# A change to a kernel

A Trainium2 kernel in raw Bass. Each change is traced through the code before it is run; then its result is given, and at the end why.

## The inputs

From the reference program:

~~~python
kernel_name = 'mk_xattn_seq_d4_seqx_r4_88f8f2'
~~~

The reference program's inputs, by name, type and shape:

~~~text
x: float32 [32, 128, 1024]
ctx_4096: float32 [32, 128, 1024]
mask_Bx1x4096_ff1: float32 [32, 1, 1024]
L0_xattn_W_in: float32 [384, 128]
L0_xattn_b_in: float32 [384]
L0_xattn_W_out: float32 [128, 128]
L0_xattn_b_out: float32 [128]
L1_xattn_Wq: float32 [1024, 1024]
L1_xattn_Aq: float32 [1024, 16]
L1_xattn_Bq: float32 [16, 1024]
L1_xattn_Wk: float32 [1024, 256]
L1_xattn_Ak: float32 [1024, 16]
L1_xattn_Bk: float32 [16, 256]
L1_xattn_Wv: float32 [1024, 256]
L1_xattn_Av: float32 [1024, 16]
L1_xattn_Bv: float32 [16, 256]
L1_xattn_Wo: float32 [1024, 1024]
L1_xattn_Ao: float32 [1024, 16]
L1_xattn_Bo: float32 [16, 1024]
L2_xattn_W_in: float32 [384, 128]
L2_xattn_b_in: float32 [384]
L2_xattn_W_out: float32 [128, 128]
L2_xattn_b_out: float32 [128]
L3_xattn_W1: float32 [6, 6]
L3_xattn_g1: float32 [6]
L3_xattn_b1: float32 [6]
L3_xattn_W2: float32 [3, 6]
L3_xattn_g2: float32 [3]
L3_xattn_b2: float32 [3]
L3_xattn_W3: float32 [1, 3]
L3_xattn_g3: float32 [1]
L3_xattn_b3: float32 [1]
~~~

## The kernel

This version passes the check below. Parts that the changes do not touch are left out, as marked.

~~~python
import numpy as np
import concourse.bass as bass
from concourse import mybir
from contextlib import ExitStack
B, C, T = 32, 128, 1024
H0, CHUNK = 8, 64
D0 = C // H0
NH, NKV = 32, 8
HD = T // NH
R = 16
LORA = 32.0 / 16.0
KNN = 30
EPS = 1e-5
NEG = -1.0e9
TINY = 1e-20
P = 128
NT = T // P
KC = T // P
# ... lines 19 to 32 stand in the diff
            return stack.enter_context(nc.sbuf_tensor(name, shape, dt))
        def sem(name):
# ... lines 35 to 43 stand in the diff
        Wk = arena[:, o:o + KC * 256].rearrange("p (k n) -> p k n", k=KC); o += KC * 256
# ... lines 45 to 52 stand in the diff
        V2flat = reg[:, 2 * T:4 * T].rearrange("p (c e d) -> p c e d", e=2, d=D0)
        hT = reg[:, 2 * T:3 * T].rearrange("p (k n) -> p k n", k=KC)
        V1 = reg[:, 3 * T:3 * T + 256]
        kexp = sb("kexp", [P, 2048])
        OT = sb("OT", [P, T])
        ctxT = sb("ctxT", [P, NT, P])
        S = [sb(f"S{n}", [P, T]) for n in range(2)]
        ET = sb("ET", [P, T])
        rel = OT[:, 0:3 * PAIRS].rearrange("p (a n) -> p a n", a=3)
        tmp = [w[:, 2 * PAIRS * n:2 * PAIRS * (n + 1)].rearrange("p (a n) -> p a n", a=2)
               for w, n in ((S[0], 0), (S[0], 1), (S[1], 0), (S[1], 1), (X1, 0))]
        pd = [sb(f"pd{n}", [P, T]) for n in range(2)]
        gbuf = [sb(f"gbuf{n}", [P, KNN, ROW]) for n in range(2)]
        mb = sb("mb", [P, 512])
        maskT = sb("maskT", [P, T])
        m8 = sb("m8", [P, 8 * ROUNDS])
        idx = sb("idx", [P, NT, 8 * ROUNDS], u32)
        idxp = sb("idxp", [P, 2, NT, KNN], u32)
        crd = sb("crd", [P, NT, KNN, 4])
        own = sb("own", [P, NT, 4])
        sph = sb("sph", [P, 3, PAIRS])
        WL = [sb(f"WL{n}", [P, 4 * P]) for n in range(2)]
        bL = sb("bL", [P, 2, 4])
        bqs = sb("bqs", [P, 2])
        bof = sb("bof", [P, 2])
        con = sb("con", [P, consts.shape[1]])
# ... lines 79 to 84 left out
        eps = con[:, 270:271]
        ones_row = con[0:1, 271:399]
        mean_w = con[:, 399:527]
        xxcol = sb("xxcol", [P, NT])
        mx = sb("mx", [P, 16])
        sm = sb("sm", [P, 16])
        bst = sb("bst", [P, 2, 6])
# ... lines 92 to 98 stand in the diff
        loraB = gbuf[1][0:R, :, :].rearrange("p a b -> p (a b)")[:, 1024:3584]
        def pb(name, n):
            return stack.enter_context(nc.psum_tensor(name, [P, 512 * n], f32))
        SC = [pb("SCA", 2), pb("SCB", 2)]
        TP = pb("TP", 2)
        PD = pb("PD", 1)
        MISC = pb("MISC", 1)
        w_ld, lora_ps, lora_done, bo_ps, prep_done = (sem(n) for n in (
            "w_ld", "lora_ps", "lora_done", "bo_ps", "prep_done"))
        ctx_ld, x_ld, mask_ld, x3_st, table_st, sph_st = (sem(n) for n in (
            "ctx_ld", "x_ld", "mask_ld", "x3_st", "table_st", "sph_st"))
        rows_in = [sem(f"rows_in{n}") for n in range(2)]
        rows_st = [sem(f"rows_st{n}") for n in range(2)]
        ctxT_ready, xx_ready, pd_ready, q_ready, k_ready, v_ready, v1_ready, hT_ready = (sem(n) for n in (
            "ctxT_ready", "xx_ready", "pd_ready", "q_ready", "k_ready", "v_ready", "v1_ready", "hT_ready"))
        scores_ready, probsT_ready, av_ready, oproj_ready, x3T_ready = (sem(n) for n in (
            "scores_ready", "probsT_ready", "av_ready", "oproj_ready", "x3T_ready"))
        sq_done, xx_evac, ctxT_evac, pd_evac, q_evac, k_evac, v1_evac, hT_evac = (sem(n) for n in (
            "sq_done", "xx_evac", "ctxT_evac", "pd_evac", "q_evac", "k_evac", "v1_evac", "hT_evac"))
        kexp_done, exp_done, et_evac, ot_evac, std_done, tab_done, sqrt_done, atan_done = (sem(n) for n in (
            "kexp_done", "exp_done", "et_evac", "ot_evac", "std_done", "tab_done", "sqrt_done", "atan_done"))
        dve_step, v2_evac, front_done, probs_done, topk_done, oproj_used, xl_done, var_done = (sem(n) for n in (
            "dve_step", "v2_evac", "front_done", "probs_done", "topk_done", "oproj_used", "xl_done", "var_done"))
# ... lines 122 to 155 stand in the diff
            A(tmp[0][:, :, :], tmp[0][:, :, :], ACT.Sqrt).then_inc(sqrt_done, 1)
            act.wait_ge(atan_in, i + 1)
            A(tmp[2][:, :, :], tmp[2][:, :, :], ACT.Arctan).then_inc(atan_done, 1)
        ROUNDS_AT = (1, 1, 1, 1, 1, 1, 1, 1, 0, 1, 1, 0)
        DIST_AT = {0: (2, 0), 1: (2, 1), 4: (4, 1), 5: (5, 0), 6: (5, 1), 7: (6, 0), 8: (7, 1)}
        NORMS_AT = {9: 0, 10: 1, 11: 2}
        BLK = stack.enter_context(nc.Block())
        waited = sem("waited")
        def settle(eng):
            eng.sem_inc(waited, 1)
        WCHUNKS = [(W, kc, w) for W, w in ((Wq, T), (Wk, NKV * HD), (Wv, NKV * HD), (Wo, T)) for kc in range(KC)]
# ... lines 167 to 171 left out
        def _(sp):
            for W, d in ((Wq, wq), (Wk, wk), (Wv, wv), (Wo, wo)):
                sp.dma_start(W, d.rearrange("(k p) n -> p k n", p=P)).then_inc(w_ld, 16)
            for n in range(4):
                sp.dma_start((loraA[:, 1024 * n:1024 * n + 1024] if n < 3 else loraO), at[n, :, :]).then_inc(w_ld, 16)
            for (lo, hi), d in (((0, 1024), bq), ((1024, 1280), bk), ((1280, 1536), bv), ((1536, 2560), bo)):
                sp.dma_start(loraB[:, lo:hi], d).then_inc(w_ld, 16)
            for n in range(2):
                sp.dma_start(WL[n][:, 0:384], w_in[n, :, :]).then_inc(w_ld, 16)
            sp.dma_start(WL[0][:, 384:512], w_out[0, :, :]).then_inc(w_ld, 16)
            sp.dma_start(WL[1][:, 384:512], w_out[1, :, :]).then_inc(w_ld, 16)
            sp.dma_start(bL[:, :, :], b_qkv).then_inc(w_ld, 16)
# ... lines 184 to 207 stand in the diff
                        sp.wait_ge(agg_ready, i * NT + NBUF)
                        sp.dma_start(X0[:, :], x3_dram[i, :, :]).then_inc(x3_ld, 16)
                    sp.wait_ge(agg_ready, i * NT + t + 1)
                    sp.dma_start(rbuf[t % NBUF].rearrange("p k r -> p (k r)"),
                                 rows_dram[t][i, :, :]).then_inc(rows_ld[t % NBUF], 16)
            sp.wait_ge(out_st, 16 * (NB + 1))
        @BLK.gpsimd
        def _(pool):
            nc.gpsimd.memset(crd[:, :, :, :], 0.0).then_inc(crd_done, 1)
            for n in range(2):
                pool.sem_inc(rows_st[n], 16)
            pool.wait_ge(prep_done, 1)
            nc.gpsimd.memset(gbuf[1][:, :, C:ROW], 0.0).then_inc(crd_done, 1)
            pool.wait_ge(crd_done, 2)
            pool.sem_inc(crd_done, NT)
            with pool.Fori(0, NB // 2) as pair:
                for odd in range(2):
# ... lines 225 to 227 left out
                    for t in range(NT):
# ... lines 229 to 231 left out
                        settle(pool)
                        for k in range(KNN):
                            nc.gpsimd.indirect_dma_start(
                                gbuf[n][:, k, :], None, table[odd],
                                bass.IndirectOffsetOnAxis(ap=idxp[:, odd, t, k:k + 1], axis=0)).then_inc(rows_in[n], 16)
                            if k == COPY_AFTER:
                                if t == 0:
                                    pool.wait_ge(rows_st[1], i * (16 * NT // 2) + 16)
                                else:
                                    pool.wait_ge(rows_in[1 - n], i * (NT // 2 * KNN * 16) + (t + 1) // 2 * KNN * 16)
# ... lines 242 to 244 left out
                                nc.gpsimd.tensor_copy(crd[:, (t - 1) % NT, :, :],
                                                      gbuf[1 - n][:, :, C:ROW]).then_inc(crd_done, 1)
            pool.wait_ge(rows_in[1], NB * NT // 2 * KNN * 16)
            settle(pool)
            nc.gpsimd.tensor_copy(crd[:, NT - 1, :, :], gbuf[1][:, :, C:ROW]).then_inc(crd_done, 1)
        @BLK.tensor
        def _(pe):
            mm = nc.tensor.matmul
# ... lines 253 to 264 left out
            def norms(b, part):
# ... lines 266 to 275 left out
            def distance(b, t, h):
# ... lines 277 to 281 left out
                mm(PD[:, :], ones_row, xxrow[0:1, h * 512:(h + 1) * 512], start=False, stop=True).then_inc(pd_ready, 1)
# ... lines 283 to 286 left out
            with pe.Fori(0, NB) as i:
                def groups(l, scores, values):
# ... lines 289 to 393 left out
                def scores1(g):
                    score_bank(1, g)
                    for b in range(2):
                        c = 2 * g + b
                        last = mm(SC[g % 2][:, b * 512:(b + 1) * 512], q_sb[:, c * P:(c + 1) * P],
                                  kexp[:, (c // 4) * 512:(c // 4 + 1) * 512], start=True, stop=True)
                    last.then_inc(scores_ready, 1)
                def values1(g):
                    for b in range(2):
                        c = 2 * g + b
                        for j in range(4):
                            h = c // 4 * 4 + j
                            last = mm(MISC[32 * j:32 * j + 32, b * P:(b + 1) * P], V1[:, h * HD:(h + 1) * HD],
                                      ET[:, b * 512 + j * P:b * 512 + (j + 1) * P], start=True, stop=True)
                    last.then_inc(av_ready, 1)
                groups(1, scores1, values1)
                for h in range(2):
                    for c in range(KC):
                        last = mm(SC[0][:, h * 512:(h + 1) * 512], OT[:, c * P:(c + 1) * P],
                                  Wo[:, c, h * 512:(h + 1) * 512], start=(c == 0), stop=(c == KC - 1))
                last.then_inc(oproj_ready, 1)
                chunk_attention(2)
                for h in range(2):
                    distance(i + 1, 0, h)
                pe.wait_ge(xl_done, i * 3 + 3)
                for t in range(NT):
# ... lines 420 to 429 stand in the diff
                    pe.wait_ge(weighted, i * NT + t + 1)
                    pe.wait_ge(agg_used, i * NT + t + 1)
                    for k in range(KNN - FOLD):
                        mm(SC[t % 2][:, 0:P], rbuf[t % NBUF][:, k, 0:C], ident, start=(k == 0), stop=False)
                    if t == 0:
                        pe.wait_ge(x3_ld, i * 16 + 16)
                    mm(SC[t % 2][:, 0:P], ident, X0[:, t * P:(t + 1) * P], start=False, stop=True)\
                        .then_inc(agg_ready, 1)
        @BLK.scalar
        def _(act):
            A = nc.scalar.activation
            act.sem_inc(x3_st, 16)
            act.sem_inc(table_st, 16)
            act.wait_ge(w_ld, N_WLD)
            for n in range(2):
                A(bqs[:, n:n + 1], bL[:, n, 0:1], ACT.Copy, scale=0.25)
            act.dma_start(ctx[:, :], ctx_in[0, :, :]).then_inc(ctx_ld, 16)
            def norms(b, part):
                act.wait_ge(xx_ready, b * 3 + part + 1)
                if part < 2:
                    A(xxrow[0:1, part * 512:(part + 1) * 512], PD[0:1, :], ACT.Copy).then_inc(xx_evac, 1)
                else:
                    A(xxcol[:, :], PD[:, 0:NT], ACT.Copy).then_inc(xx_evac, 1)
                    act.wait_ge(xx_evac, b * 3 + 3)
            def distance(b, t, h):
# ... lines 455 to 457 left out
                A(pd[t % 2][:, h * 512:(h + 1) * 512], PD[:, :], ACT.Identity,
                  bias=xxcol[:, t:t + 1], scale=2.0).then_inc(pd_evac, 1)
            act.wait_ge(ctx_ld, 16)
            A(X0[:, :], ctx[:, :], ACT.Square).then_inc(sq_done, 1)
# ... lines 462 to 465 left out
            with act.Fori(0, NB // 2) as pair:
                for odd in range(2):
                    i = pair * 2 + odd
                    def groups(l, expand, scale):
                        for g in range(4):
# ... lines 471 to 476 left out
                            A(S[g % 2][:, :], S[g % 2][:, :], ACT.Exp, scale=scale).then_inc(exp_done, 1)
                            if n in DIST_AT:
                                distance(i, *DIST_AT[n])
                            if n == 8:
                                act.dma_start(ctx[:, :], ctx_in[(i + 1) % NB, :, :]).then_inc(ctx_ld, 16)
                            if n == 9:
                                act.wait_ge(ctx_ld, i * 16 + 32)
                                act.wait_ge(pd_evac, i * 16 + 16)
                                A(X0[:, :], ctx[:, :], ACT.Square).then_inc(sq_done, 1)
# ... lines 486 to 488 left out
                            A(ET[:, :], TP[:, :], ACT.Copy).then_inc(et_evac, 1)
                            act.wait_ge(av_ready, i * 12 + n + 1)
                            A(OT[:, g * 256:(g + 1) * 256], MISC[:, 0:256], ACT.Copy).then_inc(ot_evac, 1)
                    def chunk_attention(l):
                        b = l // 2
                        act.wait_ge(k_ready, i * 3 + l + 1)
                        A(kT, SC[1][:, :], ACT.Identity, bias=bL[:, b, 1:2]).then_inc(k_evac, 1)
                        distance(i, *((6, 1) if l else (1, 0)))
                        act.wait_ge(k_evac, i * 3 + l + 1)
                        def expand(g):
                            for h in range(H0):
                                last = A(kexp[:, h * 256:(h + 1) * 256], kT[:, g * 256:(g + 1) * 256], ACT.Copy,
                                         scale=headmask[:, h:h + 1])
                            last.then_inc(kexp_done, 1)
                        expand(0)
                        for half in range(2):
# ... lines 505 to 510 left out
                            if half == 0:
                                act.wait_ge(q_ready, i * 3 + l + 1)
                                A(q_sb, SC[0][:, :], ACT.Identity, bias=bqs[:, b:b + 1], scale=0.25).then_inc(q_evac, 1)
                        distance(i, *((7, 0) if l else (1, 1)))
                        if l == 0:
                            act.wait_ge(x3_st, i * 16 + 16)
                            act.dma_start(X0[:, :], x_in[i, :, :]).then_inc(x_ld, 16)
                            act.wait_ge(ctxT_ready, i + 1)
                            act.wait_ge(own_saved, i + 1)
                            A(ctxT[:, :, :].rearrange("p t c -> p (t c)"), TP[:, :], ACT.Copy).then_inc(ctxT_evac, 1)
# ... lines 521 to 527 left out
                        A(std[:, :], mv[:, 1:2], ACT.Sqrt, bias=eps).then_inc(std_done, 1)
                    mrow = mask_in[i, :, :]
                    halves = mrow.rearrange("a (c h k) -> a c h k", h=2, k=CHUNK)
                    for h in range(2):
                        act.dma_start(mb[64 * h:64 * h + 64, :].rearrange("p (c k) -> p c k", k=CHUNK),
                                      halves[0, :, h, :].partition_broadcast(64)).then_inc(mask_ld, 16)
                    act.dma_start(maskT[:, :], mrow[0, :].partition_broadcast(P)).then_inc(mask_ld, 16)
                    chunk_attention(0)
                    act.wait_ge(k_ready, i * 3 + 2)
                    halves = kexp.rearrange("p (c j t) -> p c j t", c=4, j=4)[:, 0:2, :, :]
                    for j in range(4):
                        last = A(halves[:, :, j, :], SC[1][:, 0:256].rearrange("p (c t) -> p c t", c=2), ACT.Copy,
                                 scale=quadmask[:, j:j + 1])
                    last.then_inc(k_evac, 1)
                    act.wait_ge(v1_ready, i + 1)
                    A(V1, MISC[:, 0:256], ACT.Copy).then_inc(v1_evac, 1)
                    distance(i, 3, 1)
                    act.wait_ge(hT_ready, i + 1)
                    A(hT.rearrange("p k n -> p (k n)"), TP[:, :], ACT.Copy).then_inc(hT_evac, 1)
                    act.wait_ge(q_ready, i * 3 + 2)
                    A(q_sb, SC[0][:, :], ACT.Copy).then_inc(q_evac, 1)
                    distance(i, 4, 0)
                    act.wait_ge(k_evac, i * 3 + 2)
                    def expand1(g):
                        act.sem_inc(kexp_done, 1)
                    expand1(0)
                    groups(1, expand1, float(HD) ** -0.5)
# ... lines 555 to 557 left out
                    act.dma_start(x3_dram[i, :, :], X0[:, :]).then_inc(x3_st, 16)
                    act.wait_ge(table_st, i * 16 + 16)
                    act.wait_ge(x3T_ready, i + 1)
                    A(tab[:, :, 0:C], TP[:, :].rearrange("p (t c) -> p t c", t=NT), ACT.Copy).then_inc(tab_done, 1)
                    A(tab[:, :, C:ROW], ctxT[:, :, 0:4], ACT.Copy).then_inc(tab_done, 1)
                    act.wait_ge(tab_done, i * 2 + 2)
# ... lines 564 to 600 stand in the diff
                act.wait_ge(out_st, i * 16 + 16)
                for t in range(NT):
                    act.wait_ge(agg_ready, i * NT + t + 1 + NBUF)
                    A(X1[:, t * P:(t + 1) * P], SC[t % 2][:, 0:P], ACT.Copy).then_inc(agg_used, 1)
                act.wait_ge(agg_used, i * NT + NT + 2)
                act.dma_start(out[i, :, :], X1[:, :]).then_inc(out_st, 16)
        @BLK.vector
        def _(dve):
            V = nc.vector
            dve.sem_inc(sph_done, 1)
# ... lines 611 to 613 left out
            for n, (W, kc, w) in enumerate(WCHUNKS):
                dve.wait_ge(lora_ps, n + 1)
                V.scalar_tensor_tensor(W[:, kc, :], SC[n % 2][:, 0:w], LORA, W[:, kc, :],
                                       ALU.mult, ALU.add).then_inc(lora_done, 1)
            dve.wait_ge(lora_done, len(WCHUNKS))
            dve.wait_ge(bo_ps, 1)
            V.tensor_tensor(bof[:, :], MISC[:, 0:2], bL[:, :, 3], ALU.add).then_inc(prep_done, 1)
            dve.wait_ge(prep_done, 1)
            def relative(i):
                dve.wait_ge(crd_done, i * NT + 3)
                for c in range(3):
                    last = V.tensor_tensor(rel[:, c, :].rearrange("p (t k) -> p t k", t=NT), crd[:, :, :, c],
                                           own[:, :, c].unsqueeze(2).broadcast_to([P, NT, KNN]), ALU.subtract)
# ... lines 627 to 630 left out
            def spherical(i, step):
# ... lines 632 to 639 left out
                dve.wait_ge(sph_st, i * 16 + 16)
# ... lines 641 to 651 left out
                V.tensor_tensor(num[:, :, :], num[:, :, :], r_xy[:, :, :], ALU.mult).then_inc(atan_in, 1)
# ... lines 653 to 667 left out
                dve.sem_inc(sph_done, 1)
            dve.sem_inc(sph_st, 16)
            with dve.Fori(0, NB) as i:
                chain = [0]
                def step(ins):
                    chain[0] += 1
                    ins.then_inc(dve_step, 1)
                    dve.wait_ge(dve_step, i * DVE_STEPS + chain[0])
# ... lines 676 to 691 left out
                def groups(l, front, keys):
                    for g in range(4):
# ... lines 694 to 703 left out
                        rows = T // keys
# ... lines 705 to 709 left out
                def chunk_attention(l, x_res, y):
                    b = l // 2
                    def front(g, s):
                        rows = s[:, :].rearrange("p (b h k) -> p b h k", b=2, h=H0)
                        bias = mb[:, g * 128:(g + 1) * 128].rearrange("p (b k) -> p b k", b=2)
# ... lines 715 to 726 left out
                    if l:
                        dve.wait_ge(topk_done, i * NT + NT)
                        V.tensor_copy(idxp[:, i % 2, :, :], idx[:, :, 0:KNN]).then_inc(idxp_done, 1)
# ... lines 730 to 740 left out
                    V.bn_aggr(mv[:, :], bst[:, :, :].rearrange("p a b -> p (a b)")).then_inc(var_done, 1)
# ... lines 742 to 754 left out
                def front1(g, s):
                    sc = SC[g % 2][:, :].rearrange("p (r k) -> p r k", k=P)
                    step(V.reduce_max(mx[:, 0:8], sc, AX.X))
                    V.tensor_tensor(s[:, :].rearrange("p (r k) -> p r k", k=P), sc,
                                    mx[:, 0:8].unsqueeze(2).broadcast_to([P, 8, P]), ALU.subtract)\
                        .then_inc(front_done, 1)
                groups(1, front1, P)
# ... lines 762 to 764 left out
                V.tensor_tensor(X1[:, :], SC[0][:, :], X1[:, :], ALU.add).then_inc(xl_done, 1)
                dve.wait_ge(xl_done, i * 3 + 2)
                dve.sem_inc(oproj_used, 1)
                for _ in range(4):
                    search_round()
                chunk_attention(2, X1, X0)
# ... lines 771 to 773 left out
            def step_tail(ins):
                tail[0] += 1
                ins.then_inc(dve_step, 1)
                dve.wait_ge(dve_step, NB * DVE_STEPS + tail[0])
            relative(NB)
            spherical(NB, step_tail)
# ... lines 780 to 883 stand in the diff
                    V.tensor_tensor(b[:, 0:FOLD, 0:C], b[:, 0:FOLD, 0:C], b[:, KNN - FOLD:KNN, 0:C],
                                    ALU.add).then_inc(weighted, 1)
def constants():
    p = np.arange(P)
    c = np.zeros((P, 528), np.float32)
    c[:, 0:128] = np.eye(P)
    c[:, 128:256] = (p[:, None] // 64) == (p[None, :] // D0) % 2
    c[:, 256:264] = (p[:, None] // D0) == np.arange(H0)[None, :]
    c[:, 264:268] = (p[:, None] // HD) == np.arange(4)[None, :]
    c[:, 268] = -0.5
    c[:, 269] = -1.0
    c[:, 270] = EPS
# ... lines 896 to 901 stand in the diff
    heads = np.arange(T).reshape(2, 4, NH // NKV, HD).transpose(0, 2, 1, 3).reshape(-1)
    bias = np.stack([np.concatenate([g(f"L{l}_xattn_b_in").reshape(3, C), g(f"L{l}_xattn_b_out").reshape(1, C)])
                     for l in (0, 2)])
    return {
        "x": t(g("x")), "ctx": t(g("ctx_4096")), "mask": t(g("mask_Bx1x4096_ff1")),
        "w_in": t(np.stack([g(f"L{l}_xattn_W_in").T for l in (0, 2)])),
        "b_qkv": t(bias.transpose(2, 0, 1)),
        "w_out": t(np.stack([g(f"L{l}_xattn_W_out").T for l in (0, 2)])),
# ... lines 910 to 916 stand in the diff
    import concourse.bacc as bacc
    from concourse.bass_utils import run_bass_kernel_spmd
    nc = bacc.Bacc("TRN2", target_bir_lowering=False, num_devices=1)
    arrays = layout(inputs)
    aps = [nc.dram_tensor(f"in_{n}", a.shape, mybir.dt.from_np(a.dtype), kind="ExternalInput").ap()
           for n, a in arrays.items()]
    out = nc.dram_tensor("out", (B, C, T), mybir.dt.float32, kind="ExternalOutput").ap()
# ... lines 924 to 926 left out
~~~

## The check

Each version is built for the chip and then run in the instruction-level simulator with its race detector on. The run must end, and the outputs must be finite and agree with the reference within bounds. A version can fail by a data race, a semaphore race, a deadlock, NaN or inf, wrong values, a read of memory that it has not written, or a refusal by the build. The simulator fills memory that was never written with NaN and refuses most reads of bytes that still belong to an earlier tile.

## Change 1, to the kernel above

~~~diff
--- before.py
+++ after.py
@@ -19,14 +19,21 @@
 ROW = C + 4
 ROUNDS = 4
 PAIRS = NT * KNN
+PIECES, PW = 5, PAIRS // 5
 FOLD = 7
 COPY_AFTER = 8
 DVE_STEPS = 125
 def program(nc, x_in, ctx_in, mask_in, w_in, b_qkv, w_out, wq, wk, wv, wo, at, bq, bk, bv, bo,
-            mlp_w, consts, out, NB=B):
+            mlp_k, consts, out, NB=B):
     f32, u32 = mybir.dt.float32, mybir.dt.uint32
     ALU, ACT, AX = mybir.AluOpType, mybir.ActivationFunctionType, mybir.AxisListType
     TOTAL = NB * PAIRS
+    BATCHES = NB // min(8, NB)
+    G = PIECES * NB // BATCHES
+    GR = 3 * G
+    COLS = BATCHES * P * PW
+    CW = 512
+    NCH = COLS // CW
     stack = ExitStack()
     with stack:
         def sb(name, shape, dt=f32):
@@ -35,9 +42,10 @@
             return stack.enter_context(nc.semaphore(name))
         table = [nc.dram_tensor(f"gather_table{n}", [T, ROW], f32).ap() for n in range(2)]
         x3_dram = nc.dram_tensor("x3_scratch", [NB, P, T], f32).ap()
-        sph_dram = nc.dram_tensor("sph_scratch", [NB + 2, P, 3, PAIRS], f32).ap()
+        sph_dram = nc.dram_tensor("sph_scratch", [3, PIECES, NB, P, PW], f32).ap()
+        h3_dram = nc.dram_tensor("logit_scratch", [PIECES, NB, P, PW], f32).ap()
         rows_dram = [nc.dram_tensor(f"neighbour_rows{t}", [NB, P, KNN * ROW], f32).ap() for t in range(NT)]
-        arena = sb("arena", [P, 3 * B * PAIRS])
+        arena = sb("arena", [P, 3 * B * PAIRS + 2 * T])
         o = 0
         Wq = arena[:, o:o + KC * T].rearrange("p (k n) -> p k n", k=KC); o += KC * T
         Wo = arena[:, o:o + KC * T].rearrange("p (k n) -> p k n", k=KC); o += KC * T
@@ -45,8 +53,9 @@
         Wv = arena[:, o:o + KC * 256].rearrange("p (k n) -> p k n", k=KC); o += KC * 256
         tab = arena[:, o:o + NT * ROW].rearrange("p (t r) -> p t r", t=NT); o += NT * ROW
         xxrow = arena[:, o:o + T]; o += T
-        ctx = sb("ctx", [P, T])
-        X0 = sb("X0", [P, T])
+        o = 3 * B * PAIRS
+        ctx = arena[:, o:o + T]
+        X0 = arena[:, o + T:o + 2 * T]
         X1 = sb("X1", [P, T])
         reg = sb("reg", [P, 4 * T])
         q_sb, kT, V2 = reg[:, 0:T], reg[:, T:2 * T], reg[:, 2 * T:4 * T].rearrange("p (c n) -> p c n", c=16)
@@ -92,7 +101,7 @@
         mv = sb("mv", [P, 2])
         std = sb("std", [P, 1])
         rstd = sb("rstd", [P, 1])
-        small = sb("small", [P, 180])
+        small = sb("small", [P, 20])
         att_mx = X1[:, 0:NB * NT]
         loraA = gbuf[0][0:R, :, :].rearrange("p a b -> p (a b)")[:, 0:3072]
         loraO = gbuf[1][0:R, :, :].rearrange("p a b -> p (a b)")[:, 0:1024]
@@ -122,34 +131,33 @@
         idxp_done, own_saved, rel_done, sq_in, atan_in, sph_done, crd_done = (sem(n) for n in (
             "idxp_done", "own_saved", "rel_done", "sq_in", "atan_in", "sph_done", "crd_done"))
         rows_ld = [sem(f"rows_ld{n}") for n in range(4)]
-        mlp_ld, lin_done, h_used, stat_in, stat_ps, tstd_done, coef_done, att_in, att_exp, att_done = (sem(n) for n in (
-            "mlp_ld", "lin_done", "h_used", "stat_in", "stat_ps", "tstd_done", "coef_done", "att_in", "att_exp", "att_done"))
+        mlp_ld, stat_in, stat_ps, tstd_done, coef_done, h3_st, att_ld, att_lin, att_in, att_exp, att_done = (sem(n) for n in (
+            "mlp_ld", "stat_in", "stat_ps", "tstd_done", "coef_done", "h3_st", "att_ld", "att_lin", "att_in", "att_exp",
+            "att_done"))
+        l1_ready, l1_seen, h1_lin, h1_done, l2_ready, h2_done, a2_lin, a2_done, l3_ready, l3_seen, h3_done = (
+            sem(n) for n in ("l1_ready", "l1_seen", "h1_lin", "h1_done", "l2_ready", "h2_done", "a2_lin", "a2_done",
+                             "l3_ready", "l3_seen", "h3_done"))
         x3_ld, products, weighted, agg_ready, agg_used, out_st = (sem(n) for n in (
             "x3_ld", "products", "weighted", "agg_ready", "agg_used", "out_st"))
-        CW = min(960, TOTAL)
-        NCH = TOTAL // CW
-        SUB = CW // 2
-        chan = [arena[:, c * TOTAL:(c + 1) * TOTAL] for c in range(3)]
-        hid = [gbuf[j // 4][:, :, :].rearrange("p k r -> p (k r)")[:, (j % 4) * CW:(j % 4 + 1) * CW] for j in range(6)]
-        hstat = reg[:, 0:6 * 6 * 2 * NCH].rearrange("p (j n) -> p j n", j=6)
-        free = arena[:, TOTAL:3 * TOTAL] if NB == B else arena[:, 3 * TOTAL:3 * TOTAL + 2 * KNN * ROW]
+        chan = lambda rows, n, width: arena[0:rows, bass.ds(n * width, width)]
+        hstat = reg[:, 0:2 * 6 * NCH].rearrange("p (j n) -> p j n", j=2)
+        MK = kexp[:, 0:mlp_k.shape[1]]
+        o = 0
+        k1 = MK[0:GR, o:o + 5 * 2 * GR].rearrange("p (a n) -> p a n", a=5); o += 5 * 2 * GR
+        k2 = MK[0:GR, o:o + 2 * GR].rearrange("p (h n) -> p h n", h=2); o += 2 * GR
+        k3 = MK[0:GR, o:o + G]; o += G
+        group_mean = MK[0:GR, o:o + GR]; o += GR
+        all_mean = MK[0:G, o:o + P]; o += P
+        g1, b1, g2, b2, g3, b3 = (MK[:, o + a:o + b] for a, b in ((0, 2), (2, 4), (4, 5), (5, 6), (6, 7), (7, 8)))
+        L1w = ET[0:GR, 0:2 * GR]
+        att = arena[:, 0:TOTAL]
+        free = arena[:, B * PAIRS:B * PAIRS + 2 * KNN * ROW]
         NBUF = 4
         rbuf = [gbuf[0][:, :, :], gbuf[1][:, :, :]] + [
             free[:, n * KNN * ROW:(n + 1) * KNN * ROW].rearrange("p (k r) -> p k r", k=KNN) for n in range(2)]
-        w1, g1, b1 = small[:, 0:36].rearrange("p (j f) -> p j f", j=6), small[:, 36:42], small[:, 42:48]
-        w2, g2, b2 = small[:, 48:66], small[:, 66:69], small[:, 69:72]
-        w3, g3, b3 = small[:, 72:75], small[:, 75:76], small[:, 76:77]
-        weff = small[:, 80:98]
-        wnorm = small[:, 98:116]
-        wsum = small[:, 116:122]
-        hmv = small[:, 124:136].rearrange("p (j s) -> p j s", j=6)
-        stat = small[:, 136:142]
-        mean = small[:, 142:148]
-        tstd = small[:, 148:154]
-        gain = small[:, 154:160]
-        shift = small[:, 160:166]
-        zero = small[:, 166:167]
-        dev = small[:, 168:174]
+        hmv = small[:, 0:4].rearrange("p (j s) -> p j s", j=2)
+        stat, mean, tstd, dev = (small[:, o:o + 2] for o in (4, 6, 8, 10))
+        gain, shift = small[:, 12:16], small[:, 16:20]
         def spherical_act(act, i):
             A = nc.scalar.activation
             act.wait_ge(sq_in, i + 1)
@@ -184,24 +192,32 @@
             sp.dma_start(con[:, :], consts).then_inc(w_ld, 16)
             with sp.Fori(0, NB) as i:
                 sp.wait_ge(sph_done, i + 2)
-                sp.dma_start(sph_dram[i, :, :, :], sph[:, :, :]).then_inc(sph_st, 16)
+                sp.dma_start(sph_dram[:, :, (i + NB - 2) % NB, :, :].rearrange("c f p w -> p (c f) w"),
+                             sph[:, :, :].rearrange("p c (f w) -> p (c f) w", w=PW)).then_inc(sph_st, 16)
                 for t in range(NT):
                     sp.wait_ge(rows_in[t % 2], i * (NT // 2 * KNN * 16) + (t // 2 + 1) * KNN * 16)
                     sp.dma_start(rows_dram[t][i, :, :],
                                  gbuf[t % 2][:, :, :].rearrange("p k r -> p (k r)")).then_inc(rows_st[t % 2], 16)
             for b in (NB, NB + 1):
                 sp.wait_ge(sph_done, b + 2)
-                sp.dma_start(sph_dram[b, :, :, :], sph[:, :, :]).then_inc(sph_st, 16)
+                sp.dma_start(sph_dram[:, :, b - 2, :, :].rearrange("c f p w -> p (c f) w"),
+                             sph[:, :, :].rearrange("p c (f w) -> p (c f) w", w=PW)).then_inc(sph_st, 16)
             for n in range(2):
                 sp.wait_ge(rows_st[n], 16 * NB * NT // 2 + 16)
             sp.wait_ge(sph_st, 16 * (NB + 3))
             sp.wait_ge(x3_st, 16 * (NB + 1))
             sp.wait_ge(table_st, 16 * (NB + 1))
-            for c in range(3):
-                sp.dma_start(chan[c].rearrange("p (b n) -> p b n", b=NB),
-                             sph_dram[2:NB + 2, :, c, :].rearrange("b p n -> p b n")).then_inc(mlp_ld, 16)
-            sp.dma_start(small[:, 0:mlp_w.shape[0]], mlp_w.partition_broadcast(P)).then_inc(mlp_ld, 16)
-            sp.wait_ge(att_done, 1)
+            sp.dma_start(MK, mlp_k).then_inc(mlp_ld, 16)
+            pairs = sph_dram.rearrange("c f (g b) p w -> (c f g) (b p w)", b=BATCHES)
+            for q in range(4):
+                cols = slice(q * COLS // 4, (q + 1) * COLS // 4)
+                sp.dma_start(arena[0:GR, cols], pairs[:, cols]).then_inc(mlp_ld, 16)
+            sp.wait_ge(h3_done, NCH // 2 + 2)
+            sp.dma_start(h3_dram.rearrange("f (g b) p w -> (f g) (b p w)", b=BATCHES), arena[0:G, 0:COLS]).then_inc(h3_st, 16)
+            sp.wait_ge(h3_st, 16)
+            for f in range(PIECES):
+                sp.dma_start(att.rearrange("p (b f w) -> p b f w", f=PIECES, w=PW)[:, :, f, :],
+                             h3_dram[f, :, :, :].rearrange("b p w -> p b w")).then_inc(att_ld, 16)
             with sp.Fori(0, NB) as i:
                 for t in range(NT):
                     if t == NBUF - 1:
@@ -420,10 +436,59 @@
                     last = nc.tensor.transpose(TP[:, t * P:(t + 1) * P], X0[:, t * P:(t + 1) * P], ident)
                 last.then_inc(x3T_ready, 1)
             pe.wait_ge(pd_evac, NB * 16 + 2)
-            for n in range(6):
-                pe.wait_ge(stat_in, n + 1)
-                w = 6 if n < 2 else 3 if n < 4 else 1
-                mm(PD[:, 0:w], mean_w, stat[:, 0:w], start=True, stop=True).then_inc(stat_ps, 1)
+            def first_layer(n, u):
+                for h in range(2):
+                    last = mm(SC[u][0:GR, h * CW:(h + 1) * CW], L1w[:, h * GR:(h + 1) * GR], chan(GR, n, CW),
+                              start=True, stop=True)
+                last.then_inc(l1_ready, 1)
+            def second_layer(n, u):
+                pe.wait_ge(h1_done, n + 1)
+                pe.wait_ge(h2_done, n + 1)
+                for h in range(2):
+                    last = mm(TP[0:GR, u * CW:(u + 1) * CW], k2[:, h, :], S[u][0:GR, h * CW:(h + 1) * CW],
+                              start=(h == 0), stop=(h == 1))
+                last.then_inc(l2_ready, 1)
+            def norm_sums(l):
+                for n in range(2):
+                    pe.wait_ge(stat_in, 2 * l + n + 1)
+                    if l < 2:
+                        w = 2 - l
+                        mm(PD[0:GR, 0:w], group_mean, stat[0:GR, 0:w], start=True, stop=True).then_inc(stat_ps, 1)
+                    else:
+                        mm(PD[:, 0:1], all_mean, stat[0:G, 0:1], start=True, stop=True).then_inc(stat_ps, 1)
+            pe.sem_inc(l2_ready, 2)
+            pe.sem_inc(l3_ready, 2)
+            pe.wait_ge(coef_done, 1)
+            pe.wait_ge(mlp_ld, 80)
+            with pe.Fori(0, NCH // 2) as i:
+                for u in range(2):
+                    pe.wait_ge(l1_seen, i * 2 + u + 1)
+                    first_layer(i * 2 + u, u)
+            norm_sums(0)
+            pe.wait_ge(coef_done, 2)
+            first_layer(0, 0)
+            with pe.Fori(0, NCH // 2 - 1) as i:
+                for u in range(2):
+                    n = i * 2 + u
+                    pe.wait_ge(h1_lin, n + 2)
+                    first_layer(n + 1, 1 - u)
+                    second_layer(n, u)
+            pe.wait_ge(h1_lin, NCH)
+            first_layer(NCH - 1, 1)
+            second_layer(NCH - 2, 0)
+            second_layer(NCH - 1, 1)
+            norm_sums(1)
+            with pe.Fori(0, NCH // 4) as i:
+                for u in range(2):
+                    n = i * 2 + u
+                    pe.wait_ge(a2_done, n + 1)
+                    pe.wait_ge(l3_seen, n + 1)
+                    pe.wait_ge(h3_done, n + 1)
+                    for h in range(2):
+                        last = mm(SC[u][0:G, h * CW:(h + 1) * CW], k3, S[u][0:GR, h * CW:(h + 1) * CW],
+                                  start=True, stop=True)
+                    last.then_inc(l3_ready, 1)
+            norm_sums(2)
             pe.sem_inc(agg_ready, NBUF)
             with pe.Fori(0, NB) as i:
                 for t in range(NT):
@@ -564,37 +629,48 @@
                     act.dma_start(table[odd].rearrange("(t p) r -> p t r", p=P), tab).then_inc(table_st, 16)
             spherical_act(act, NB)
             spherical_act(act, NB + 1)
-            act.wait_ge(mlp_ld, 64)
-            n = 0
-            act.wait_ge(coef_done, 1)
-            for p in range(2):
-                if p:
-                    act.wait_ge(stat_ps, 2)
-                    A(tstd[:, 0:6], PD[:, 0:6], ACT.Sqrt, bias=eps).then_inc(tstd_done, 1)
-                    act.wait_ge(coef_done, 2)
-                for c in range(NCH):
-                    for j in range(6):
-                        if n >= 6:
-                            act.wait_ge(h_used, n - 5)
-                        w = weff if p == 0 else wnorm
-                        A(hid[j], chan[0][:, c * CW:(c + 1) * CW], ACT.Identity, scale=w[:, 3 * j:3 * j + 1],
-                          bias=(zero if p == 0 else shift[:, j:j + 1])).then_inc(lin_done, 1)
-                        n += 1
-            act.wait_ge(stat_ps, 4)
-            A(tstd[:, 0:3], PD[:, 0:3], ACT.Sqrt, bias=eps).then_inc(tstd_done, 1)
-            act.wait_ge(coef_done, 3)
-            for c in range(NCH):
-                for m in range(3):
-                    act.wait_ge(h_used, n - (5 if c == 0 else 2))
-                    A(hid[m], chan[m][:, c * CW:(c + 1) * CW], ACT.Identity, scale=gain[:, m:m + 1],
-                      bias=shift[:, m:m + 1]).then_inc(lin_done, 1)
-                    n += 1
-            act.wait_ge(stat_ps, 6)
-            A(tstd[:, 0:1], PD[:, 0:1], ACT.Sqrt, bias=eps).then_inc(tstd_done, 1)
-            act.wait_ge(coef_done, 4)
-            A(chan[1], chan[0], ACT.Identity, scale=gain[:, 0:1], bias=shift[:, 0:1]).then_inc(lin_done, 1)
-            act.wait_ge(att_in, 1)
-            A(chan[0], chan[0], ACT.Exp).then_inc(att_exp, 1)
+            act.sem_inc(h1_lin, 2)
+            act.sem_inc(h3_done, 2)
+            def norm_root(l, rows):
+                act.wait_ge(stat_ps, 2 * l + 2)
+                w = 2 if l == 0 else 1
+                A(tstd[0:rows, 0:w], PD[0:rows, 0:w], ACT.Sqrt, bias=eps[0:rows, :]).then_inc(tstd_done, 1)
+                act.wait_ge(coef_done, l + 2)
+            norm_root(0, GR)
+            with act.Fori(0, NCH // 2) as i:
+                for u in range(2):
+                    n = i * 2 + u
+                    act.wait_ge(l1_ready, n + NCH + 1)
+                    act.wait_ge(l2_ready, n + 1)
+                    for h in range(2):
+                        last = A(S[u][0:GR, h * CW:(h + 1) * CW], SC[u][0:GR, h * CW:(h + 1) * CW], ACT.Identity,
+                                 scale=gain[0:GR, h:h + 1], bias=shift[0:GR, h:h + 1])
+                    last.then_inc(h1_lin, 1)
+            norm_root(1, GR)
+            def second_norm(n, u):
+                act.wait_ge(l3_ready, n + 1)
+                A(S[u][0:GR, :], chan(GR, n, 2 * CW), ACT.Identity,
+                  scale=gain[0:GR, 2:3], bias=shift[0:GR, 2:3]).then_inc(a2_lin, 1)
+            def logits(n, u):
+                act.wait_ge(l3_ready, n + 3)
+                A(chan(G, n, 2 * CW), SC[u][0:G, :], ACT.Copy).then_inc(h3_done, 1)
+            second_norm(0, 0)
+            with act.Fori(0, NCH // 4 - 1) as i:
+                for u in range(2):
+                    second_norm(i * 2 + u + 1, 1 - u)
+                    logits(i * 2 + u, u)
+            second_norm(NCH // 2 - 1, 1)
+            logits(NCH // 2 - 2, 0)
+            logits(NCH // 2 - 1, 1)
+            norm_root(2, P)
+            act.wait_ge(att_ld, 16 * PIECES)
+            for q in range(4):
+                part = att[:, q * TOTAL // 4:(q + 1) * TOTAL // 4]
+                A(part, part, ACT.Identity, scale=gain[:, 3:4], bias=shift[:, 3:4]).then_inc(att_lin, 1)
+            for q in range(4):
+                part = att[:, q * TOTAL // 4:(q + 1) * TOTAL // 4]
+                act.wait_ge(att_in, q + 1)
+                A(part, part, ACT.Exp).then_inc(att_exp, 1)
             act.sem_inc(agg_used, 2)
             act.sem_inc(out_st, 16)
             with act.Fori(0, NB) as i:
@@ -780,104 +856,105 @@
             relative(NB + 1)
             spherical(NB + 1, step_tail)
             step = step_tail
-            dve.wait_ge(mlp_ld, 64)
-            step(V.reduce_sum(wsum, w1[:, :, 3:6], AX.X))
-            step(V.tensor_scalar(wsum, wsum, -1.0 / 3.0, None, ALU.mult))
-            we = weff.rearrange("p (j f) -> p j f", j=6)
-            step(V.tensor_tensor(we, w1[:, :, 0:3], w1[:, :, 3:6], ALU.add))
-            V.memset(zero, 0.0)
-            step(V.tensor_tensor(we, we, wsum.unsqueeze(2).broadcast_to([P, 6, 3]), ALU.add))
+            dve.sem_inc(l1_seen, 2)
+            dve.sem_inc(h2_done, 2)
+            dve.sem_inc(l3_seen, 2)
+            dve.wait_ge(mlp_ld, 80)
+            V.tensor_tensor(L1w, k1[:, 0, :], k1[:, 1, :], ALU.add)
+            step(V.tensor_tensor(k1[:, 2, :], k1[:, 2, :], k1[:, 3, :], ALU.add))
+            step(V.tensor_tensor(k1[:, 2, :], k1[:, 2, :], k1[:, 4, :], ALU.add))
+            step(V.scalar_tensor_tensor(L1w, k1[:, 2, :], -1.0 / 3.0, L1w, ALU.mult, ALU.add))
             dve.sem_inc(coef_done, 1)
-            norms = [0]
-            def batch_norm(width, g, b):
+            def batch_norm(l, rows, out_rows, g, b):
+                w, o = ((2, 0), (1, 2), (1, 3))[l]
                 settle(dve)
-                for j in range(width):
-                    last = V.bn_aggr(hmv[:, j, :], hstat[:, j, :])
+                for j in range(w):
+                    last = V.bn_aggr(hmv[0:rows, j, :], hstat[0:rows, j, :])
                 step(last)
-                step(V.tensor_copy(stat[:, 0:width], hmv[:, 0:width, 0]))
+                step(V.tensor_copy(stat[0:rows, 0:w], hmv[0:rows, 0:w, 0]))
                 dve.sem_inc(stat_in, 1)
-                dve.wait_ge(stat_ps, 2 * norms[0] + 1)
-                step(V.tensor_copy(mean[:, 0:width], PD[:, 0:width]))
-                step(V.tensor_tensor(dev[:, 0:width], hmv[:, 0:width, 0], mean[:, 0:width], ALU.subtract))
-                step(V.tensor_tensor(dev[:, 0:width], dev[:, 0:width], dev[:, 0:width], ALU.mult))
-                step(V.tensor_tensor(stat[:, 0:width], dev[:, 0:width], hmv[:, 0:width, 1], ALU.add))
+                dve.wait_ge(stat_ps, 2 * l + 1)
+                step(V.tensor_copy(mean[0:out_rows, 0:w], PD[0:out_rows, 0:w]))
+                step(V.tensor_tensor(dev[0:rows, 0:w], hmv[0:rows, 0:w, 0], mean[0:rows, 0:w], ALU.subtract))
+                step(V.tensor_tensor(dev[0:rows, 0:w], dev[0:rows, 0:w], dev[0:rows, 0:w], ALU.mult))
+                step(V.tensor_tensor(stat[0:rows, 0:w], dev[0:rows, 0:w], hmv[0:rows, 0:w, 1], ALU.add))
                 dve.sem_inc(stat_in, 1)
-                norms[0] += 1
-                dve.wait_ge(tstd_done, norms[0])
-                step(V.reciprocal(gain[:, 0:width], tstd[:, 0:width]))
-                step(V.tensor_tensor(gain[:, 0:width], gain[:, 0:width], g, ALU.mult))
-                step(V.tensor_tensor(dev[:, 0:width], gain[:, 0:width], mean[:, 0:width], ALU.mult))
-                step(V.tensor_tensor(shift[:, 0:width], b, dev[:, 0:width], ALU.subtract))
-            n = 0
-            for p in range(2):
-                w = weff if p == 0 else wnorm
-                for c in range(NCH):
-                    cols = slice(c * CW, (c + 1) * CW)
-                    for j in range(6):
-                        dve.wait_ge(lin_done, n + 1)
-                        n += 1
-                        for f in (1, 2):
-                            step(V.scalar_tensor_tensor(hid[j], chan[f][:, cols], w[:, 3 * j + f:3 * j + f + 1], hid[j],
-                                                        ALU.mult, ALU.add))
-                        if p == 0:
-                            for h in range(2):
-                                last = V.bn_stats(hstat[:, j, (2 * c + h) * 6:(2 * c + h + 1) * 6],
-                                                  hid[j][:, h * SUB:(h + 1) * SUB])
-                            last.then_inc(h_used, 1)
-                        else:
-                            step(V.scalar_tensor_tensor(hid[j], hid[j], 0.2, hid[j], ALU.mult, ALU.max))
-                    if p:
-                        for m in range(3):
-                            step(V.tensor_scalar(chan[m][:, cols], hid[0], w2[:, 6 * m:6 * m + 1], None, ALU.mult))
-                            for j in range(1, 6):
-                                last = V.scalar_tensor_tensor(chan[m][:, cols], hid[j], w2[:, 6 * m + j:6 * m + j + 1],
-                                                              chan[m][:, cols], ALU.mult, ALU.add)
-                                step(last)
-                        dve.sem_inc(h_used, 6)
-                        for m in range(3):
-                            for h in range(2):
-                                step(V.bn_stats(hstat[:, m, (2 * c + h) * 6:(2 * c + h + 1) * 6],
-                                                chan[m][:, c * CW + h * SUB:c * CW + (h + 1) * SUB]))
-                if p == 0:
-                    dve.wait_ge(h_used, n)
-                    batch_norm(6, g1, b1)
-                    step(V.tensor_tensor(wnorm.rearrange("p (j f) -> p j f", j=6), we,
-                                         gain.unsqueeze(2).broadcast_to([P, 6, 3]), ALU.mult))
-                else:
-                    batch_norm(3, g2, b2)
+                dve.wait_ge(tstd_done, l + 1)
+                gain_l, shift_l = gain[0:out_rows, o:o + w], shift[0:out_rows, o:o + w]
+                step(V.reciprocal(gain_l, tstd[0:out_rows, 0:w]))
+                step(V.tensor_tensor(gain_l, gain_l, g[0:out_rows, :], ALU.mult))
+                step(V.tensor_tensor(dev[0:out_rows, 0:w], gain_l, mean[0:out_rows, 0:w], ALU.mult))
+                step(V.tensor_tensor(shift_l, b[0:out_rows, :], dev[0:out_rows, 0:w], ALU.subtract))
                 dve.sem_inc(coef_done, 1)
-            for c in range(NCH):
-                cols = slice(c * CW, (c + 1) * CW)
-                for m in range(3):
-                    dve.wait_ge(lin_done, n + 1)
-                    n += 1
-                    step(V.scalar_tensor_tensor(hid[m], hid[m], 0.2, hid[m], ALU.mult, ALU.max))
-                step(V.tensor_scalar(chan[0][:, cols], hid[0], w3[:, 0:1], None, ALU.mult))
-                for m in (1, 2):
-                    step(V.scalar_tensor_tensor(chan[0][:, cols], hid[m], w3[:, m:m + 1], chan[0][:, cols],
-                                                ALU.mult, ALU.add))
-                dve.sem_inc(h_used, 3)
+            with dve.Fori(0, NCH // 2) as i:
+                for u in range(2):
+                    n = i * 2 + u
+                    dve.wait_ge(l1_ready, n + 1)
+                    settle(dve)
+                    for h in range(2):
+                        last = V.bn_stats(hstat[0:GR, h, bass.ds(n * 6, 6)], SC[u][0:GR, h * CW:(h + 1) * CW])
+                    last.then_inc(l1_seen, 1)
+            dve.wait_ge(l1_seen, NCH + 2)
+            batch_norm(0, GR, GR, g1, b1)
+            def leaky(n, u, lin, done):
+                s = S[u][0:GR, :]
+                dve.wait_ge(lin, n)
+                V.scalar_tensor_tensor(s, s, 0.2, s, ALU.mult, ALU.max).then_inc(done, 1)
+            def second_stats(n, u):
+                dve.wait_ge(l2_ready, n + 3)
+                settle(dve)
+                V.bn_stats(hstat[0:GR, 0, bass.ds(n * 6, 6)], TP[0:GR, u * CW:(u + 1) * CW])
+                V.tensor_copy(chan(GR, n, CW), TP[0:GR, u * CW:(u + 1) * CW]).then_inc(h2_done, 1)
+            leaky(3, 0, h1_lin, h1_done)
+            with dve.Fori(0, NCH // 2 - 1) as i:
+                for u in range(2):
+                    leaky(i * 2 + u + 4, 1 - u, h1_lin, h1_done)
+                    second_stats(i * 2 + u, u)
+            leaky(NCH + 2, 1, h1_lin, h1_done)
+            second_stats(NCH - 2, 0)
+            second_stats(NCH - 1, 1)
+            dve.wait_ge(h2_done, NCH + 2)
+            batch_norm(1, GR, GR, g2, b2)
+            def third_stats(n, u):
+                dve.wait_ge(l3_ready, n + 3)
+                settle(dve)
                 for h in range(2):
-                    step(V.bn_stats(hstat[:, 0, (2 * c + h) * 6:(2 * c + h + 1) * 6],
-                                    chan[0][:, c * CW + h * SUB:c * CW + (h + 1) * SUB]))
-            batch_norm(1, g3, b3)
-            dve.sem_inc(coef_done, 1)
-            dve.wait_ge(lin_done, n + 1)
-            step(V.scalar_tensor_tensor(chan[0], chan[1], 0.2, chan[1], ALU.mult, ALU.max))
-            a = chan[0].rearrange("p (r k) -> p r k", k=KNN)
-            over = [P, NB * NT, KNN]
-            step(V.reduce_max(att_mx, a, AX.X))
-            V.tensor_tensor(a, a, att_mx.unsqueeze(2).broadcast_to(over), ALU.subtract).then_inc(att_in, 1)
-            dve.wait_ge(att_exp, 1)
-            step(V.reduce_sum(att_mx, a, AX.X))
-            step(V.reciprocal(att_mx, att_mx))
-            V.tensor_tensor(a, a, att_mx.unsqueeze(2).broadcast_to(over), ALU.mult).then_inc(att_done, 1)
-            dve.wait_ge(att_done, 1)
+                    last = V.bn_stats(hstat[0:G, 0, bass.ds(n * 12 + h * 6, 6)], SC[u][0:G, h * CW:(h + 1) * CW])
+                last.then_inc(l3_seen, 1)
+            leaky(1, 0, a2_lin, a2_done)
+            with dve.Fori(0, NCH // 4 - 1) as i:
+                for u in range(2):
+                    leaky(i * 2 + u + 2, 1 - u, a2_lin, a2_done)
+                    third_stats(i * 2 + u, u)
+            leaky(NCH // 2, 1, a2_lin, a2_done)
+            third_stats(NCH // 2 - 2, 0)
+            third_stats(NCH // 2 - 1, 1)
+            dve.wait_ge(l3_seen, NCH // 2 + 2)
+            batch_norm(2, G, P, g3, b3)
+            rows = NB * NT // 4
+            quarters = [(att[:, q * TOTAL // 4:(q + 1) * TOTAL // 4].rearrange("p (r k) -> p r k", k=KNN),
+                         att_mx[:, q * rows:(q + 1) * rows]) for q in range(4)]
+            def shifted(q):
+                a, m = quarters[q]
+                dve.wait_ge(att_lin, q + 1)
+                step(V.scalar_tensor_tensor(a, a, 0.2, a, ALU.mult, ALU.max))
+                step(V.reduce_max(m, a, AX.X))
+                V.tensor_tensor(a, a, m.unsqueeze(2).broadcast_to([P, rows, KNN]), ALU.subtract).then_inc(att_in, 1)
+            shifted(0)
+            for q in range(4):
+                if q < 3:
+                    shifted(q + 1)
+                a, m = quarters[q]
+                dve.wait_ge(att_exp, q + 1)
+                step(V.reduce_sum(m, a, AX.X))
+                step(V.reciprocal(m, m))
+                V.tensor_tensor(a, a, m.unsqueeze(2).broadcast_to([P, rows, KNN]), ALU.mult).then_inc(att_done, 1)
+            dve.wait_ge(att_done, 4)
             with dve.Fori(0, NB) as i:
                 for t in range(NT):
                     b = rbuf[t % NBUF]
                     dve.wait_ge(rows_ld[t % NBUF], i * (NT // NBUF * 16) + (t // NBUF + 1) * 16)
-                    weights = arena[:, bass.ds(i * PAIRS + t * KNN, KNN)]
+                    weights = att[:, bass.ds(i * PAIRS + t * KNN, KNN)]
                     V.tensor_tensor(b[:, :, 0:C], b[:, :, 0:C], weights.unsqueeze(2).broadcast_to([P, KNN, C]),
                                     ALU.mult).then_inc(products, 1)
                     dve.wait_ge(products, i * NT + t + 1)
@@ -896,6 +973,25 @@
     c[:, 271:399] = 1.0
     c[:, 399:527] = 1.0 / P
     return c
+def mlp_layout(d):
+    g = lambda n: np.asarray(d[f"L3_xattn_{n}"])
+    groups = PIECES * min(8, np.asarray(d["x"]).shape[0])
+    def blocks(w):
+        k = np.zeros((w.shape[0], groups, w.shape[1], groups), w.dtype)
+        for n in range(groups):
+            k[:, n, :, n] = w
+        return k.reshape(w.shape[0] * groups, -1)
+    w1, w2, w3 = g("W1"), g("W2"), g("W3")
+    rep = lambda v: np.repeat(v, groups)[:, None]
+    parts = [blocks(w1[:, 0:3].T), blocks(w1[:, 3:6].T)]
+    parts += [blocks(np.stack([w1[:, 3 + c]] * 3)) for c in range(3)]
+    parts += [blocks(w2[:, 0:3].T), blocks(w2[:, 3:6].T), blocks(w3.T)]
+    parts += [np.repeat(np.repeat(np.eye(3, dtype=np.float32), groups, 0), groups, 1) / np.float32(groups)]
+    full = np.zeros((P, P), np.float32)
+    full[0:groups, :] = 1.0 / groups
+    parts += [full] + [rep(v) for n in ("g1", "b1") for v in (g(n)[0:3], g(n)[3:6])] + [rep(g("g2")), rep(g("b2"))]
+    parts += [np.full((P, 1), g(n)[0], np.float32) for n in ("g3", "b3")]
+    return np.concatenate([np.pad(a, ((0, P - a.shape[0]), (0, 0))) for a in parts], axis=1)
 def layout(d):
     g = lambda n: np.asarray(d[n])
     t = lambda a: np.ascontiguousarray(a)
@@ -910,7 +1006,7 @@
         "wq": t(g("L1_xattn_Wq")[:, heads]), "wk": t(g("L1_xattn_Wk")), "wv": t(g("L1_xattn_Wv")), "wo": t(g("L1_xattn_Wo")[heads]),
         "at": t(np.stack([g(f"L1_xattn_A{n}").T for n in "qkv"] + [g("L1_xattn_Ao")[heads].T])),
         "bq": t(g("L1_xattn_Bq")[:, heads]), "bk": t(g("L1_xattn_Bk")), "bv": t(g("L1_xattn_Bv")), "bo": t(g("L1_xattn_Bo")),
-        "mlp_w": t(np.concatenate([g(f"L3_xattn_{n}{l}").reshape(-1) for l in (1, 2, 3) for n in ("W", "g", "b")])),
+        "mlp_k": mlp_layout(d),
         "consts": constants(),
     }
 def kernel(**inputs):
~~~

### Trace

**Step 1. The diff, hunk by hunk.**
- Constants: PIECES 5, PW 48. With NB=32: BATCHES 4, G 40, GR 120, COLS 4·128·48 = 24576, CW 512, NCH 48, TOTAL 7680.
- DRAM: `sph_dram` becomes [3,5,NB,P,48]; `h3_dram` is new.
- SBUF: `arena` grows by 2048 floats, and `ctx` and `X0` move into it at 23040 and 24064. `small` shrinks. `MK` lies in `kexp`, `L1w` in `ET`, `hstat` in `reg`.
- Semaphores: new `l1_*`, `h1_*`, `l2_ready`, `h2_done`, `a2_*`, `l3_*`, `h3_*`, `att_ld`, `att_lin`.
- SP: new sph stores, chunk loads, an h3 round trip; the wait on `att_done` goes.
- PE, ACT, DVE: the MLP becomes matmuls over SC, TP and PD; the softmax is split into quarters.
- Host: `mlp_layout` builds `mlp_k`.

**Step 2. Space and views.** Two tensors of T leave and 2·T join the arena, so the sum falls by the 160 floats of `small`. Main-loop arena use is 8192·2 + 2048·2 + 1056 + 1024 = 22560, below 23040, so `ctx` is clear of `xxrow`. `MK` is 1200+240+40+120+128+8 = 1736 columns, within 2048. `hstat` is 2·6·48 = 576 columns.

**Step 3. Host layout.** `blocks(w1[:, 0:3].T)` gives rows (c, group) and columns (j, group): 120×240. Column half h holds outputs 3h..3h+2. The five blocks match `a=5`. DVE forms Wa + Wb − (sum of the Wb columns)/3, the old `weff`. `k2` accumulates both halves of j; `k3` is 120×40. `group_mean` is block-diagonal 1/40, and `all_mean` is 1/40 on 40 rows to 128 columns. g1 takes two columns, then b1, g2, b2, g3, b3 follow as sliced. All agree.

**Step 4. sph stores.** Iteration i stores batch i−2 at `(i + NB - 2) % NB`. Trips 0 and 1 put stand-in data in slots 30 and 31; b=32 and 33 overwrite them. Are those two writes to slot 30 ordered? DVE waits `sph_st` at i·16+16 before rewriting `sph`, and SP waits `sph_done` b+2, so the early store has landed. SBUF strides 240 and 48 merge as (c f), as do the DRAM ones.

**Step 5. Arena load against ctx and X0.** Columns up to 24576 cover `ctx` and half of `X0`. Could PE still read `ctx` for `distance(i + 1, 0, h)` in the last trip? Those matmuls precede the X0 transposes, and matmuls complete in program order (the Trainium skill, TensorE page). `x3T_ready` leads to `tab_done`, then `table_st`, on which SP waits for 16·(NB+1). `x3_st` covers the X0 store; ACT has awaited the last `ctx_ld`. `kexp` and `ET` are released by the same chain.

**Step 6. First pass.** PE waits `l1_seen` n+1 with 2 given in advance: n=0 needs 1, n=2 needs 3 (chunk 0 read), n=47 needs 48. DVE waits `l1_ready` n+1. `coef_done` 1 and `mlp_ld` 80 (five DMAs) precede the operands. SC[u] is read by DVE alone here. `dve.wait_ge(l1_seen, NCH + 2)` covers all 48.

**Step 7. Second pass.** ACT chunk 0 waits `l1_ready` 49. PE at n waits `h1_lin` n+2: n=1 needs 3, so SC[0] has been read. Tail: `h1_lin` 48 means chunks 0..45, freeing SC[1] for chunk 47. `second_layer(n)` needs `h2_done` n+1, hence chunk n−2 is out of TP[u]. ACT rewrites S[u] after `l2_ready` n+1, hence after chunk n−2's matmul. DVE `leaky(3,0)` handles chunk 0; the last loop trip has `leaky(49,0)`, chunk 46, and then `leaky(50,1)`, chunk 47. The copy over `chan(GR,n,CW)` follows `l2_ready` n+3, when PE has finished chunk n. TP start flags are per bank, one open group in each.

**Step 8. Third pass.** ACT `second_norm(n)` waits `l3_ready` n+1 and writes S[u]. DVE chunk 0 is `leaky(1,0)`, last `leaky(24,1)`, chunk 23. PE needs `a2_done`, `l3_seen` and `h3_done` at n+1, the last two with 2 given. For n=2, both readers of chunk 0 are done. No cycle: `second_norm(n+1)` needs only l3 of n−1. SP waits `h3_done` 26 = 24+2.

**Step 9. Two readers of SC[u].** `logits(n,u)` waits `l3_ready` n+3 and reads `SC[u][0:G, :]`; `third_stats(n,u)` waits the same value and reads the same banks. Does anything order ACT against DVE here? In steady trips DVE runs a leaky first, but at n=23 both wait only for PE. No printed line orders them. They are two reads, so no value depends on their order and memory semantics hold. The Trainium skill's PSUM page says simultaneous reads by ScalarE and VectorE of one bank and quadrant raise an error on silicon. Whether the check's detector counts read against read is not settled by the code. This stays open.

**Step 10. Norms.** `norm_sums` waits `stat_in` 1..6; DVE reads PD before its second increment, and ACT's root is awaited through `tstd_done`. Aggregates use 288 written entries each time (48·6, 48·6, 24·12). Chunks of 512 equal the halves implied by `bst` over T. For l=2, `mean` fills 128 rows while `dev` uses 40, then outputs fill 128.

**Step 11. Attention and the removed wait.** `h3_dram` rows are (f g), as loaded; five reloads make `att_ld` 80, with index b·240+f·48+w, matching `i * PAIRS + t * KNN`. With `att_done` gone, can row loads overwrite live arena? `free` is 7680..15600, and SP itself waited on `h3_st` 16; ACT's reads ended before `h3_done`. X0's reload is later still. `gbuf` is free behind `agg_ready`, given after `norm_sums(2)`. Quarters are 1920 = 64·30, with `att_lin`, `att_in`, `att_exp` at q+1, and DVE waits `att_done` 4.

**Step 12. Weighing.** Counts, aliases and layout all close. The riskiest new write is the load over `ctx`/`X0`, closed by `sp.wait_ge(table_st, 16 * (NB + 1))`. The sole remaining suspicion is the unordered pair of PSUM reads in step 9, which would surface as a bank conflict if the detector treats reads that way. The forecast is a pass, with that reservation.

Verdict before the run: it passes the check (chance of passing: 64 in 100).

### Result

The version failed with a data race.

~~~text
PsumBankConflict: PSUM bank conflict (core 0): DVE READ(SCA) and the earlier Activation READ(SCA) both use PSUM bank 0, partitions 0-31, and nothing orders them: the earlier instruction is Activation instruction #5010 and engine DVE is only synchronized with Activation instructions through #5009.
Prior Instruction I-3899 : ACT Activation out=[dt.float32@arena_set:R[Activation_tmp_3897][[25088, 40], [1, 1024]]] in=[dt.float32@SCA_set:[[1024, 40], [1, 1024]], 0, 1, 0] func=ActivationFunctionType.Copy  update:S[h3_done]++1
Current Instruction I-5190 : DVE BNStats out=[dt.float32@reg_set:R[DVE_tmp_5195][[4096, 40], [1, 6]]] in=[dt.float32@SCA_set:[[1024, 40], [1, 512]]] 
~~~

## Trying a fix

Step 9 found it: Activation #5010, the Copy of `logits(n, u)`, and DVE's 40-row BNStats of `third_stats(n, u)` both read bank 0 of SCA; DVE is synchronized only through #5009. `third_stats` must also await `h3_done` at n + 3, which counts that Copy above the two given.

~~~diff
--- before.py
+++ after.py
@@ -918,4 +918,5 @@
             def third_stats(n, u):
                 dve.wait_ge(l3_ready, n + 3)
+                dve.wait_ge(h3_done, n + 3)
                 settle(dve)
                 for h in range(2):
~~~

Both BNStats of chunk n now follow its Copy, and PE rewrites the banks only after `l3_seen` and `h3_done`. No cycle forms: `logits(n, u)` needs the matmuls of chunk n, and `second_norm` before it those of chunk n-1; neither needs `third_stats` of chunk n. The last wait is 26, exactly the final count. The remaining risk is a fault in the attention tail that this conflict hid. A pass is likely. Chance of passing: 79 in 100.

The patched version passed the check.

The run confirms that the added wait clears the reported conflict, and that the conflict hid no second fault that the check reports; the patched version was not run on a chip. It cures the fault and gives up the overlap of the two reads of one chunk. "must also await" is too strong: `logits` could instead await `l3_seen` at n + 3, since `third_stats(n, u)` does not need `logits(n, u)` in the failing version.

## Why change 1 failed

The deciding rule, from the message and the Trainium skill's PSUM page, is that two engines may not touch one bank and quadrant at once, reads included.

Before the change the MLP kept its layers in SBUF. Its one PSUM tile, PD, was read by DVE for the mean and by ACT for the root, and the second `stat_in` increment stood between them.

A run on a chip would be harmed if the reads overlap: the page measured `PSUM_COLLISION`, status 1004, and mostly wrong data for this pairing. This kernel was not run on a chip.

The trace in hindsight. The forecast of a pass was wrong, though step 9 had the fault in hand. It found that "No printed line orders them", then held that "no value depends on their order and memory semantics hold", and left open whether read against read counts.

The Trainium skill's PSUM page settles that for a chip: colliding readers mostly get wrong data. The result settles it for the check, which reports reads by two engines of one PSUM bank and quadrant, with nothing ordering them, as a data race. Step 12 should therefore have ranked this as the failure.

Step 9 also implied that the `leaky` in steady trips gives some shelter, and singled out n=23. It gives none: `leaky` of chunk n+1 waits for `second_norm(n+1)`, which ACT issues before `logits(n)`, so every trip is exposed.

Steps 6 and 7 hold: DVE is the only reader of SC in the first pass, and ACT in the second. The patched version passed with one added wait, so the counts of step 8 hold too.

To carry over. When a change gives a PSUM tile a second reader on another engine, look for a wait between the two readers. A shared wait on the matmul does not order them, and by the PSUM page accesses of two engines to one bank and quadrant collide when they overlap, two reads included.
